# A change to a kernel

A Trainium2 kernel in raw Bass. Each change is traced through the code before it is run; then its result is given, and at the end why.

## The inputs

From the reference program:

~~~python
kernel_name = 'mk_macaron_d1_jaxref_r4_24a286'
~~~

The reference program's inputs, by name, type and shape:

~~~text
L0_attn_x: float32 [2, 2048, 256]
L0_attn_Wq: float32 [256, 256]
L0_attn_bq: float32 [256]
L0_attn_Wk: float32 [256, 256]
L0_attn_bk: float32 [256]
L0_attn_Wv: float32 [256, 256]
L0_attn_bv: float32 [256]
L0_attn_Wo: float32 [256, 256]
L0_attn_bo: float32 [256]
L0_ffn_gate_w: float32 [16, 256]
L0_ffn_Wg: float32 [16, 512, 256]
L0_ffn_Wu: float32 [16, 512, 256]
L0_ffn_Wd: float32 [16, 256, 512]
L0_ffn_Ws_g: float32 [512, 256]
L0_ffn_Ws_u: float32 [512, 256]
L0_ffn_Ws_d: float32 [256, 512]
~~~

## The kernel

This version passes the check below. Parts that the changes do not touch are left out, as marked.

~~~python
from contextlib import ExitStack
import numpy as np
B, S, D = 2, 2048, 256
N = B * S
P = 128
NT = N // P
TPB = S // P
NQ = NT // 4
E, F = 16, 512
CAP = S * 2 // E
H, HD = 16, 16
VW = HD + 1
DC = D // P
FC = F // P
ROW = D + E
WQ = 16
EPS = 1e-5
# ... lines 18 to 23 stand in the diff
        self.sem, self.by, self.base, self.total = sem, by, 0, 0
    def part(self, ins, amount):
        ins.then_inc(self.sem, amount)
        self.total += amount
    def done(self, ins):
        self.part(ins, self.by)
# ... lines 30 to 32 left out
    def at(self, n):
        return self.sem, self.base + n * self.by
    def wait(self, eng, n):
        if n > 0:
            eng.wait_ge(*self.at(n))
class Steps:
    def __init__(self, sem, names):
        self.sem, self.names, self.K = sem, names, len(names)
        self.at = {n: k for k, n in enumerate(names)}
# ... lines 42 to 46 left out
    def wait(self, eng, name, i, d=0):
        v = self.value(name, i, d)
        if isinstance(v, int) and v <= 0:
            return
        eng.wait_ge(self.sem, v)
    def done(self, ins, name):
        assert self.names[self.next] == name, (self.names[self.next], name)
        self.next = (self.next + 1) % self.K
        ins.then_inc(self.sem, 1)
    def skip(self, eng, i, names):
        first = self.at[names[0]]
# ... lines 58 to 71 left out
class Program:
    def __init__(self, nc, ins, out):
        import concourse.bass as bass
        from concourse import mybir
        self.nc, self.bass, self.ins, self.out = nc, bass, ins, out
# ... lines 77 to 79 left out
        def dram(name, shape):
            return nc.dram_tensor(name, shape, self.f32, kind="Internal").ap()
        self.x1 = dram("x_after_ffn1", [N, D])
# ... lines 83 to 86 left out
    def counter(self, name, by=1):
        if name not in self.signals:
            self.signals[name] = Signal(self.own.sem(name), by)
        return self.signals[name]
    def region(self, st, name, size):
        at = self.nc.sbuf_base + -self.nc.sbuf_base % 32
        st.sb(name, [P, size // 4])
        assert self.nc.sbuf_base == at + size
        return lambda n_, shape, dt, off=0: self.nc.alloc_sbuf_tensor_at(
            f"{name}_{n_}_{self.nc.next_id()}", shape, dt, offset=at + off)
    def settle(self, eng):
        eng.sem_inc(self.settled, 1)
    def scope(self):
# ... lines 100 to 102 left out
        st.sb = lambda name, shape, dt=self.f32: st.enter_context(nc.sbuf_tensor(tag + name, shape, dt))
        st.ps = lambda name, shape, dt=self.f32: st.enter_context(nc.psum_tensor(tag + name, shape, dt))
# ... lines 105 to 107 left out
    def load_stack(self, eng, dst, a, head, sem):
        tab, ds = self.qk[a], self.bass.ds
        for lo, n in ((0, 2 * HD), (2 * HD, HD)) if a == 0 else ((0, HD), (HD, 2 * HD)):
            eng.dma_start(dst[lo:lo + n, :].bitcast(self.f32), tab[ds(head * (2 * HD), n), :]).then_inc(sem, 16)
    def product3(self, pe, out, w_hi, w_lo, x_hi, x_lo, start, stop):
        pe.matmul(out, w_hi, x_hi, start=start, stop=False)
        pe.matmul(out, w_hi, x_lo, start=False, stop=False)
        return pe.matmul(out, w_lo, x_hi, start=False, stop=stop)
    def load_constants(self, st):
        nc, ALU = self.nc, self.ALU
        self.ident = st.sb("ident", [P, P])
# ... lines 119 to 122 left out
        route = st.sb("route", [P, P + G + 8 + 1 + B * E + P])
# ... lines 124 to 127 left out
        self.pick = route[:, P + G + 9:P + G + 9 + B * E]
        self.same_expert = route[:, P + G + 9 + B * E:]
        self.bits = st.sb("bits", [P, NBITS], self.i32)
        self.powers = st.sb("powers", [P, NBITS])
        self.gate = st.sb("gate", [P, DC, 7 * 2 * E], self.f32r)
        self.eps = st.sb("eps", [P, 1])
        self.tile_of = st.sb("tile_of", [P, TPB, E], self.bf16)
        self.settled = st.sem("settled")
# ... lines 136 to 141 stand in the diff
            @blk.sync
            def _(sp):
                def load_x(q):
                    self.counter(f"x{q}", 16).done(sp.dma_start(self.first_x[:, q, :, :], self.ins["x"].rearrange("(q t p) d -> q p t d", t=4, p=P)[q]))
                load_x(0)
                sp.dma_start(self.ident[:, :], self.ins["c_ident"]).then_inc(s_id, 16)
                sp.dma_start(raw[:, :], self.ins["c_masks"]).then_inc(s_in, 16)
                sp.dma_start(self.bits[:, :], self.ins["c_bits"]).then_inc(s_in, 16)
                sp.dma_start(gate[:, :, :], self.ins["gate_wT"].rearrange("(c p) e -> p c e", p=P)).then_inc(s_gate, 16)
                sp.dma_start(route[:, :], self.ins["c_route"]).then_inc(s_id, 16)
                for q in range(1, EARLY):
# ... lines 153 to 159 left out
            def _(dve):
# ... lines 161 to 164 left out
                for k, m in enumerate((self.tri, self.ones)):
                    dve.tensor_copy(m[:, :], raw[:, k * P:(k + 1) * P])
# ... lines 167 to 169 left out
                at = 3 * 2 * E
                dve.tensor_copy(self.gate[:, :, at:at + E], gate[:, :, :]).then_inc(s_cast, 1)
                dve.wait_ge(s_cast, 2)
# ... lines 173 to 179 stand in the diff
        KN = 6
        with self.scope() as t, nc.Block() as blk:
            KB = 1024
            region = lambda name, size: self.region(t, name, size)
            columns_at = [region(f"columns{h}", 32 * KB) for h in range(2)]
# ... lines 185 to 187 left out
            XT = [columns_at[h]("XT", [P, J, DC, W], f32r) for h in range(2)]
            wts = [weights_at[k]("wts", [P, 6, DC * F], f32r) for k in range(2)]
            xn_all = weights_at[0]("xn", [P, KN, 4, D], f32)
            hT = [hidden_at(f"hT{h}", [P, 2, FC, W], f32r, 16 * KB * h) for h in range(2)]
            assert first == 0 or self.x_at == hidden_base
            xq_all = hidden_at("xq", [P, J, 4, D], f32)
            raw = [t.sb("raw_g", [P, DC, F]), t.sb("raw_u", [P, DC, F]), t.sb("raw_d", [P, FC, D])]
            gl, hf = t.sb("gl", [P, 2, W]), t.sb("hf", [P, 2, W])
            eo = t.sb("eo", [P, 2, 4, D])
            xr = t.sb("xr", [P, 2, 4, ROW])
            wt = t.sb("wt", [P, 2, 4])
# ... lines 199 to 202 left out
            std, rstd, shift = (t.sb(n_, [P, 2, 4]) for n_ in ("std", "rstd", "shift"))
# ... lines 204 to 207 left out
            pD = t.ps("pD", [P, 2, 2, D])
            pX, pC = t.ps("pX", [P, W]), t.ps("pC", [P, W])
# ... lines 210 to 218 left out
            xq = lambda q: (self.first_x if q < first else xq_all)[:, q, :, :]
            xn = lambda q: xn_all[:, q % KN, :, :]
            def weight(k, w, h):
                return wts[k][:, 2 * w + h, :].rearrange("p (c f) -> p c f", c=FC if w == 2 else DC)
            slot = lambda s: 1 if s < J else s % 2
            column = lambda s: s if s < J else s % 2
            sig = self.counter
            s_x = [sig(f"x{q}", 16) for q in range(J)]
            s_raw = [sig(f"raw{w}", 16) for w in range(3)]
            s_stored = [sig(f"stored{k}", 16) for k in range(KN)]
            s_scores = sig("scores_stored", 16 * 4 * B)
            s_res = [sig(f"res{k}", 16) for k in range(2)]
            s_so = [sig(f"shared_out{k}", 16) for k in range(2)]
            s_rows = [sig(f"gathered{k}", 64) for k in range(2)]
            s_sc = [sig(f"scattered{k}", 64) for k in range(2)]
            s_lg, s_lgT = sig("pe_lg"), sig("act_lgT")
            s_LT, s_L, s_turned, s_T, s_G, s_U, s_D, s_tot, s_rpe = (sig("pe_" + n_) for n_ in
                ("LT", "L", "rows", "T", "G", "U", "D", "tot", "route"))
            s_std, s_xn, s_xh, s_ex, s_gelu, s_hh, s_wh = (sig("act_" + n_) for n_ in
                ("std", "xn", "xh", "ex", "gelu", "hh", "wh"))
            s_st6, s_mv, s_rstd, s_shift, s_xl, s_soft, s_rowed, s_mul, s_hl, s_ev, s_wl, s_wt, s_dif, s_cnt, s_v, s_go, s_hot, s_idx = (
# ... lines 240 to 245 stand in the diff
            G = P // WQ
            NG = E // G
            FAR, ROUND = 4096.0, float(3 << 22)
            diag = t.sb("diag", [P, B * E])
            thr, need = t.sb("thr", [P, B, E]), t.sb("need", [P, B, E])
            gt, eq, sel = (t.sb(n_, [P, B, TPB, E], bf16) for n_ in ("gt", "eq", "sel"))
            hi, lo = t.sb("hi", [P, B * TE], bf16), t.sb("lo", [P, B * TE], bf16)
# ... lines 253 to 256 left out
            fits = spare[:, 1, 0:B * TE].rearrange("p (b t e) -> p b t e", b=B, e=E)
# ... lines 258 to 379 left out
            tv, xv, ov = quads(self.table[:, 0:D]), quads(x), quads(out)
# ... lines 381 to 387 left out
            def _(sp):
                def load_x(q):
                    s_x[q].done(sp.dma_start(xq(q), xv[q]))
                def load_weight(e, w):
                    s_wl.wait(sp, 3 * (e - 1) + w + 1)
# ... lines 393 to 404 left out
                for w in range(3):
                    s_wls.wait(sp, w + 1)
                    s_raw[w].done(sp.dma_start(raw[w][:, :, :], expert_src[w][0]))
                with nc.allow_non_contiguous_dma(reason="64-byte rows"):
                    for b in range(B):
                        for j in range(4):
                            s_scores.part(sp.dma_start(self.table[:, D:ROW].rearrange("(b j t p) e -> b j p t e", b=B, t=4, p=P)[b][j],
# ... lines 412 to 415 left out
                    load_weight(1, w)
                for d in range(4, J):
                    load_residual(d)
# ... lines 419 to 424 stand in the diff
                    t_.wait_ge(*s_xn.at(q + 1))
                    s_xh.wait(t_, 2 * (q - 1))
                    s_xl.wait(t_, 2 * (q - 1))
                    for j in range(4):
                        for c in range(DC):
                            m = t_.transpose(pT(q, c)[:, j * P:(j + 1) * P], xn(q)[:, j, c * P:(c + 1) * P], self.ident[:, :])
                    s_LT.done(m)
                def logits(q):
                    t_.wait_ge(*s_xl.at(2 * (q + 1)))
                    b, r = q // 4, q % 4
                    for c in range(DC):
                        for h in range(2):
                            m = t_.matmul(pL(b), self.gate[:, c, (3 - r) * 2 * E:(3 - r) * 2 * E + P], XT[h][:, q, c, :],
                                          start=(r, c, h) == (0, 0, 0), stop=(r, c, h) == (3, DC - 1, 1))
# ... lines 439 to 444 left out
                def side(s, h):
                    if h == "l":
                        turn_logits(1)
                    if (s, h) in search:
                        s_cnt.wait(t_, search[s, h] + 1)
                        s_tot.done(t_.matmul(pC[:, 0:1], self.same_expert[:, :], cnt[:, :], start=True, stop=True))
                    for step in route_pe.get((s, h), []):
                        step(t_)
                def gu(s, f, hook={}):
                    i = s - 1
                    n, k, col = 4 * i + f, slot(i), column(i)
                    if f == 0:
# ... lines 457 to 459 left out
                        else:
                            s_wl.wait(t_, 3 * (i - J) + 2)
                    for w, (ps, user, by) in enumerate(((pG, s_gelu, s_G), (pU, s_mul, s_U))):
                        user.wait(t_, n - 1)
                        for c in range(DC):
                            cols = slice(f * P, (f + 1) * P)
                            m = self.product3(t_, ps(f % 2), weight(k, w, 0)[:, c, cols], weight(k, w, 1)[:, c, cols],
                                              XT[0][:, col, c, :], XT[1][:, col, c, :], c == 0, c == DC - 1)
                            if c == DC - 1:
# ... lines 469 to 501 stand in the diff
                    if item > J:
                        s_xl.wait(t_, 2 * (item - 1) + c + 1)
                    for q in range(4):
                        m = t_.transpose(turned(c)[:, q * P:(q + 1) * P], xr[:, item % 2, q, c * P:(c + 1) * P], self.ident[:, :])
                    s_T.done(m)
# ... lines 507 to 513 left out
                for s in range(1, J + 1):
                    gu(s, 0, {(0, 1): "a"} if s > 1 else {(0, 0): "l"})
                    gu(s, 1, {(0, 1): "b"} if s > 1 else {})
                    if s == 1:
                        t_.wait_ge(*s_soft.at(B))
                        for j in range(4):
                            m = t_.transpose(pX[:, j * P:(j + 1) * P], scores[:, j, :, :, :].rearrange("p b t e -> p (b t e)"),
                                             self.ident[:, :])
# ... lines 522 to 531 left out
                turn(J, 0)
                turn(J, 1)
                for s in range(J + 1, NI + 2):
                    if s <= NI:
                        gu(s, 0)
                        gu(s, 1)
# ... lines 538 to 544 stand in the diff
                        gu(s, 2)
                        gu(s, 3)
            @blk.scalar
            def _(a):
                def deviation(q):
                    a.wait_ge(*s_mv.at(q + 1))
                    s_rstd.wait(a, q - 1)
                    s_std.done(a.activation(std[:, q % 2, :], mv[:, q % 2, :, 1], ACT.Sqrt, bias=self.eps[:, :]))
                def normalize(q):
# ... lines 554 to 557 left out
                    for j in range(4):
                        m = a.activation(xn(q)[:, j, :], xq(q)[:, j, :], ACT.Identity, bias=shift[:, q % 2, j:j + 1],
                                         scale=rstd[:, q % 2, j:j + 1])
                    s_xn.done(m)
                def columns(q):
                    a.wait_ge(*s_LT.at(q + 1))
                    for c in range(DC):
                        s_xh.done(a.activation(XT[0][:, q, c, :], pT(q, c), ACT.Copy))
                def gathered(item):
                    s_U.wait(a, 4 * (item - 1))
                    for c in range(DC):
                        s_T.wait(a, 2 * (item - J) + c + 1)
# ... lines 570 to 578 left out
                def hidden(s, f):
# ... lines 580 to 585 left out
                    if f == 0:
                        s_D.wait(a, 2 * (i - 1))
                    s_hh.done(a.activation(hT[0][:, i % 2, f, :], hf[:, f % 2, :], ACT.Copy))
                def split(item, w):
                    s_raw[w].wait(a, item - J + 2)
# ... lines 591 to 594 left out
                    elif w < 2:
                        s_U.wait(a, 4 * (item - 1))
                    else:
                        s_D.wait(a, 2 * (item - 1))
# ... lines 599 to 615 left out
                a.wait_ge(*s_xn.at(J))
# ... lines 617 to 632 left out
            def _(v):
                def statistics(q):
                    v.wait_ge(*s_x[q].at(1))
# ... lines 636 to 640 left out
                    s_std.wait(v, q - 1)
# ... lines 642 to 646 left out
                def scale(q):
                    v.wait_ge(*s_std.at(q + 1))
                    s_xn.wait(v, q - 1)
# ... lines 650 to 653 left out
                def low_columns(q):
                    for c in range(DC):
                        v.wait_ge(*s_xh.at(2 * q + c + 1))
# ... lines 657 to 679 left out
                def side(s, h):
                    n = search.get((s, h))
                    if n is not None:
                        if n == 0:
                            link(v, v.tensor_copy(cand[:, :], self.bits[:, 0:1]))
                        else:
                            decide(n - 1)
                        s_cnt.done(v.tensor_scalar(ge[:, :], rows[:, :, :].rearrange("p j k -> p (j k)"), cand[:, :].bitcast(f32),
                                                   None, ALU.is_ge, ALU.add, accum_out=cnt[:, :]))
                        if n + 1 < NBITS:
                            link(v, v.tensor_tensor(either[:, :], cand[:, :], self.bits[:, n + 1:n + 2], ALU.bitwise_or))
                    elif hooks.index((s, h)) == NBITS if (s, h) in hooks else False:
                        decide(NBITS - 1)
                    for step in route_dve.get((s, h), []):
                        step(v)
                def mul(s, f):
# ... lines 696 to 699 left out
                    s_hl.wait(v, n - 1)
# ... lines 701 to 705 left out
                def gathered(item):
                    for c in range(DC):
                        v.wait_ge(*s_xh.at(2 * item + c + 1))
                        s_xl.done(v.tensor_tensor(XT[1][:, column(item), c, :], turned(c),
                                                  XT[0][:, column(item), c, :].bitcast(f32), ALU.subtract))
                def evacuate(s, h):
                    d = s - 2
                    k = d % 2
                    if h == 0:
                        if d < J:
                            v.wait_ge(*s_res[k].at(d // 2 + 1))
                        else:
                            s_so[k].wait(v, J // 2)
                            s_sc[k].wait(v, (d - J) // 2)
                            s_wt.wait(v, d - J + 1)
                    v.wait_ge(*s_D.at(2 * d + h + 1))
                    for r in range(2):
                        q = 2 * h + r
                        if d < J:
                            m = v.scalar_tensor_tensor(eo[:, k, q, :], pD[:, h, r, :], 0.5, eo[:, k, q, :], ALU.mult, ALU.add)
# ... lines 726 to 731 stand in the diff
                    s_wt.done(v.tensor_copy(wt[:, item % 2, :].unsqueeze(1), col))
                def split(item, w):
                    s_wh.wait(v, 3 * (item - J + 1) + w + 1)
                    split_lo(v, slot(item), w, s_wl)
# ... lines 736 to 779 left out
                side(J + 1, "a")
# ... lines 781 to 787 left out
                for s in range(J + 1, NI + 2):
                    if s < NI:
                        split(s, 0)
                    if s <= NI:
                        mul(s, 0)
                        mul(s, 1)
                        low(s, 0)
                        low(s, 1)
# ... lines 796 to 802 stand in the diff
                        gate_weights(s)
                        split(s, 2)
                    if s <= NI:
# ... lines 806 to 810 left out
            def _(g):
                def gather(item):
                    k, e = item % 2, item - J
                    if e >= 2:
                        s_T.wait(g, 2 * (e - 1))
                        s_wt.wait(g, e - 1)
                    self.settle(g)
                    rows_ = idx[:, e, :, :].rearrange("p b h -> p (b h)")
                    for q in range(4):
                        s_rows[k].part(g.indirect_dma_start(xr[:, k, q, :], None, self.table[:, :],
                                                            bass.IndirectOffsetOnAxis(rows_[:, q:q + 1], 0)), 16)
                def scatter(item):
                    k, e = item % 2, item - J
                    if e == 0:
                        for n_ in range(2):
                            s_so[n_].wait(g, J // 2)
                    else:
# ... lines 828 to 834 stand in the diff
                                                          None, compute_op=ALU.add), 16)
                for q in range(J):
                    g.wait_ge(*s_xn.at(q + 1))
                    if q >= KN:
                        s_stored[q % KN].wait(g, 1)
                    s_stored[q % KN].done(g.dma_start(tv[q], xn(q)))
                    if 3 <= q <= 5:
                        s_wh.wait(g, q - 2)
                        split_lo(g, 1, q - 3, s_wls)
                for d in range(J):
                    g.wait_ge(*s_ev.at(2 * (d + 1)))
                    s_so[d % 2].done(g.dma_start(ov[d], eo[:, d % 2, :, :]))
# ... lines 847 to 852 left out
                        gather(J + 1)
                for s in range(J + 1, NI + 2):
                    if J + 1 < s + 1 < NI and s > J:
# ... lines 856 to 863 stand in the diff
        nc, ALU, ACT, bass, AX = self.nc, self.ALU, self.ACT, self.bass, self.AX
        f32, f32r, bf16, sig = self.f32, self.f32r, self.bf16, self.counter
# ... lines 866 to 872 stand in the diff
            xq = t.sb("xq", [P, 3, 4, D])
            xn = t.sb("xn", [P, 2, 4, D])
            st6, mv = t.sb("st6", [P, 2, 4, 6]), t.sb("mv", [P, 2, 4, 2])
            std, rstd, shift = (t.sb(n_, [P, 2, 4]) for n_ in ("std", "rstd", "shift"))
            xT = [self.sk_at(f"xT{h}", [P, 2, DC, W], f32r, (16 + 8 * h) * 1024) for h in range(2)]
            turn_pair = self.sq_at("turns", [P, 2, 4, W], f32, 16 * 1024)
            turn_last = self.rows_at("turns", [P, 4, W], f32, 24 * 1024)
            turns = [turn_pair[:, 0, :, :], turn_pair[:, 1, :, :], turn_last[:, :, :]]
            half = [self.rows_at(f"half{h}", [P, KS, 2, W], f32r, 12 * 1024 * h) for h in range(2)]
            squares = t.sb("squares", [P, 4, W], bf16)
# ... lines 883 to 885 left out
            pX = t.ps("pX", [P, DC, W])
            pQ = t.ps("pQ", [P, 3, W])
            pV = t.ps("pV", [P, 2, 2, D])
# ... lines 889 to 899 stand in the diff
            def _(sp):
                def load(q):
                    s_xn.wait(sp, q - 2)
                    s_x[q % 3].done(sp.dma_start(xq[:, q % 3, :, :], xv[q]))
                def store(n):
                    q, a_ = n // 2, n % 2
                    sp.wait_ge(*s_lo.at(n + 1))
                    bb, cc = q // (J // B), q % (J // B)
                    for part in range(2):
                        for u in range(2):
# ... lines 910 to 922 stand in the diff
                for q in range(J):
                    if q + 3 < J:
                        load(q + 3)
# ... lines 926 to 932 left out
            def _(t_):
                def turn(q):
                    t_.wait_ge(*s_xn.at(q + 1))
                    for c in range(DC):
                        s_xl.wait(t_, 2 * (q - 1) + c + 1)
                        for j in range(4):
                            m = t_.transpose(pX[:, c, j * P:(j + 1) * P], xn[:, q % 2, j, c * P:(c + 1) * P], self.ident[:, :])
                        s_T.done(m)
                def rows(n):
                    q, k = n // 4, n % 4
                    t_.wait_ge(*s_xl.at(2 * (q + 1)))
                    t_.wait_ge(*s_wl.at(1))
                    s_sq.wait(t_, n - 2)
                    for c in range(DC):
                        cols = slice(k * P, (k + 1) * P)
                        m = self.product3(t_, pQ[:, n % 3, :], w[0][:, c, cols], w[1][:, c, cols],
                                          xT[0][:, q % 2, c, :], xT[1][:, q % 2, c, :], c == 0, c == DC - 1)
                    s_Q.done(m)
                def values(q):
                    for r in range(2):
                        s_ve.wait(t_, 2 * (q - 1) + r + 1)
                        for j in range(2):
                            tok = slice((2 * r + j) * P, (2 * r + j + 1) * P)
                            for c in range(DC):
                                m = self.product3(t_, pV[:, r, j, :], xT[0][:, q % 2, c, tok], xT[1][:, q % 2, c, tok],
                                                  w[0][:, c, 2 * D:], w[1][:, c, 2 * D:], c == 0, c == DC - 1)
                        s_V.done(m)
                def norms(q):
                    t_.wait_ge(*s_sq.at(4 * (q + 1)))
                    s_norm.wait(t_, q // 2)
                    for a_ in range(2):
                        at = 64 * a_ + 32 * (q % 2)
# ... lines 965 to 971 stand in the diff
                    if q >= 1:
                        norms(q - 1)
                    rows(4 * q + 1)
                    if q + 1 < J:
                        turn(q + 1)
# ... lines 977 to 981 left out
                s_tt.done(t_.transpose(pN[0:1, 0:P], top[:, :], self.ident[:, :]))
            @blk.scalar
            def _(a):
                def deviation(q):
                    a.wait_ge(*s_mv.at(q + 1))
                    s_rstd.wait(a, q - 1)
                    s_std.done(a.activation(std[:, q % 2, :], mv[:, q % 2, :, 1], ACT.Sqrt, bias=self.eps[:, :]))
                def normalize(q):
                    a.wait_ge(*s_shift.at(q + 1))
                    s_T.wait(a, 2 * (q - 1))
# ... lines 992 to 997 stand in the diff
                    for c in range(DC):
                        a.wait_ge(*s_T.at(2 * q + c + 1))
                        s_xh.done(a.activation(xT[0][:, q % 2, c, :], pX[:, c, :], ACT.Copy))
# ... lines 1001 to 1007 stand in the diff
                    self.s_rows[n % KS].wait(a, n // KS)
                    s_hi.done(a.activation(half[0][:, n % KS, :, :], turns[n % 3][:, 0:2, :], ACT.Copy))
                def value(q):
                    for r in range(2):
                        a.wait_ge(*s_V.at(2 * q + r + 1))
                        dst = self.vres[:, 4 * q + 2 * r:4 * q + 2 * r + 2, 0:H * VW].rearrange("p t (h w) -> p t h w", w=VW)
                        a.wait_ge(*s_clear.at(2))
                        for j in range(2):
# ... lines 1016 to 1027 stand in the diff
                    if q >= 1:
                        high(2 * q - 1)
                    if q + 2 < J:
                        deviation(q + 2)
                    if q + 1 < J:
                        columns(q + 1)
# ... lines 1034 to 1036 left out
                    if q + 2 < J:
                        normalize(q + 2)
                    value(q)
                high(2 * J - 1)
# ... lines 1041 to 1049 stand in the diff
                    s_std.wait(v, q - 1)
                    s_shift.wait(v, q - 1)
                    self.settle(v)
                    for j in range(4):
                        m = v.bn_aggr(mv[:, q % 2, j, :], st6[:, q % 2, j, :])
                    s_mv.done(m)
                def scale(q):
                    v.wait_ge(*s_std.at(q + 1))
                    s_xn.wait(v, q - 1)
                    s_rstd.done(v.reciprocal(rstd[:, q % 2, :], std[:, q % 2, :]))
                    v.wait_ge(*s_rstd.at(q + 1))
                    s_shift.done(v.scalar_tensor_tensor(shift[:, q % 2, :], mv[:, q % 2, :, 0], -1.0, rstd[:, q % 2, :],
                                                        ALU.mult, ALU.mult))
                def low_columns(q):
                    for c in range(DC):
                        v.wait_ge(*s_xh.at(2 * q + c + 1))
                        s_xl.done(v.tensor_tensor(xT[1][:, q % 2, c, :], pX[:, c, :], xT[0][:, q % 2, c, :].bitcast(f32), ALU.subtract))
# ... lines 1067 to 1073 stand in the diff
                        m = v.scalar_tensor_tensor(turns[k][:, to, :], pQ[:, n % 3, :], bias[:, n % 4:n % 4 + 1],
                                                   trig[:, cs, at:at + W], ALU.add, ALU.mult)
                    s_turn.done(m)
                def largest(q):
# ... lines 1078 to 1081 left out
                with nc.allow_low_precision(reason="zeros and ones"):
                    s_set.done(v.tensor_reduce(head_of[:, 0:H], self.ident[:, :].rearrange("p (h w) -> p h w", w=HD // 2), AX.X, ALU.add))
# ... lines 1084 to 1107 left out
                s_flag.done(v.tensor_tensor(prod[:, :], best[:, 0:1], best[:, 1:2], ALU.mult))
# ... lines 1109 to 1111 left out
            @blk.gpsimd
            def _(g):
                s_clear.done(g.memset(zero[:, :], 0.0))
# ... lines 1115 to 1120 stand in the diff
                def turned(n):
                    k = n % 3
                    g.wait_ge(*s_turn.at(2 * (n + 1)))
                    g.tensor_tensor(turns[k][:, 0, :], turns[k][:, 0, :], turns[k][:, 2, :], ALU.subtract)
                    s_y.done(g.tensor_tensor(turns[k][:, 1, :], turns[k][:, 1, :], turns[k][:, 3, :], ALU.add))
                def low(n):
                    g.wait_ge(*s_hi.at(n + 1))
                    s_lo.done(g.tensor_tensor(half[1][:, n % KS, :, :], turns[n % 3][:, 0:2, :],
                                              half[0][:, n % KS, :, :].bitcast(f32), ALU.subtract))
                for n in range(2 * J):
                    turned(n)
# ... lines 1132 to 1137 stand in the diff
        OFF = S - P
        with self.scope() as t, nc.Block() as blk:
            qa, ka = t.sb("qa", [KR, S], self.f32r), t.sb("ka", [KR, S], self.f32r)
            qc = t.sb("qc", [KR, P], self.f32r)
            mask = t.sb("mask", [P, OFF + S], self.bf16)
            ident = t.sb("ident", [P, P], self.bf16)
            mx = t.sb("mx", [P, TPB])
            halves = t.sb("halves", [TPB, 2, P], self.f32r)
            pS = t.ps("pS", [P, S])
# ... lines 1147 to 1149 left out
            dve_h = t.steps("dve_head", ["hi", "lo"])
            pe_h = t.steps("pe_head", ["turned"])
            s_ld, s_st, s_go = t.sem("load"), t.sem("store"), t.sem("go")
            s_mask, s_ident = t.sem("mask"), t.sem("ident")
# ... lines 1154 to 1162 left out
            def _(sp):
                def run(sp):
                    for n in range(3):
                        self.s_rows[n].wait(sp, (2 * NQ - n + 2) // 3)
                    def head(h):
# ... lines 1168 to 1170 left out
                        dve_h.wait(sp, "lo", h)
# ... lines 1172 to 1177 left out
            def _(g):
                def run(g):
                    g.memset(mask[:, :], 0.0).then_inc(s_mask, 1)
                    g.wait_ge(s_mask, 1)
                    g.affine_select(out=mask[:, :], in_=mask[:, :], compare_op=ALU.is_ge, fill=NEG, base=OFF,
                                    pattern=[[-1, OFF + S]], channel_multiplier=1).then_inc(s_mask, 1)
                guarded(g, run)
            @blk.vector
            def _(v):
                def run(v):
                    v.tensor_copy(ident[:, :], self.ident[:, :]).then_inc(s_ident, 1)
                    v.sem_inc(s_go, 1)
                    def head(h):
# ... lines 1191 to 1201 left out
                        dve_h.done(v.tensor_scalar(halves[:, 0, :], pM[:, 0:P], -1.0, None, ALU.mult), "hi")
                        dve_h.wait(v, "hi", h)
# ... lines 1204 to 1239 left out
        k, pair, at = g % 2, hh // 2, 64 * (hh % 2) + 3 * HD
        head = g * 4 + hh
        self.s_ld[k][pair].part(sp.dma_start(self.sq[at:at + 2, k, pair, :].bitcast(self.f32), self.shift[head]), 16)
    def attention(self, x, out):
        nc, ALU, ACT, bass = self.nc, self.ALU, self.ACT, self.bass
        f32, f32r, sig = self.f32, self.f32r, self.counter
# ... lines 1246 to 1250 left out
        RING = 3
        with self.scope() as t, nc.Block() as blk:
            sq, sk, vres = self.sq, self.sk, self.vres
# ... lines 1254 to 1263 left out
            raw = turned_at("raw", [P, DC, D], f32)
# ... lines 1265 to 1300 left out
            first = {j: min(n for n, i_ in enumerate(items) if i_[0] == j) for j in range(len(blocks))}
# ... lines 1302 to 1306 left out
            slot, piece_at, split_at = [], {}, {}
            spent, w, free = 0, 0, 0
            while len(slot) < len(items):
# ... lines 1310 to 1322 left out
                waits = len(slot) < len(items) and known[len(slot)] <= w
# ... lines 1324 to 1342 left out
            s_w, s_b = sig("attn_w", 16), sig("attn_bias", 16)
# ... lines 1344 to 1349 left out
            s_copy, s_rs, s_y, s_yq, s_free, s_yT, s_wh, s_xb = (sig("attn_dve_" + n_) for n_ in
# ... lines 1351 to 1392 left out
            def _(t_):
# ... lines 1394 to 1403 left out
                def scores(u):
                    kind, a_, b_ = units[u]
                    s_exp.wait(t_, u - RING + 1)
                    to = pS[:, u % RING, :, :]
# ... lines 1408 to 1444 left out
                def project(m_, c, r):
                    t_.wait_ge(*s_wh.at(2))
                    k, n_ = split_no[m_, c], place[m_, c, r]
                    t_.wait_ge(*s_yT.at(2 * k + 2 + 2 * (k == len(quads) - 1 and r)))
                    if (m_, c, r) in late:
                        t_.wait_ge(*s_exp.at(NU))
                        to = at_end(m_, c, r)
                    else:
                        s_free.wait(t_, n_)
                        to = pT[:, :]
# ... lines 1455 to 1474 left out
            def _(a):
                for u, (kind, a_, b_) in enumerate(units):
                    a.wait_ge(*s_S.at(u + 1))
                    if kind == "pair":
# ... lines 1479 to 1482 left out
                        to = pr[:, at:at + 2, :]
                    else:
                        if a_ >= 2:
                            s_O.wait(a, max(item_no[a_ - 2, "cut", c] for c in ((1, 3), (1, 3), (2,))[b_]) + 1)
                        to = prs[:, a_ % 2, 2 * b_:2 * b_ + 2, :]
# ... lines 1488 to 1503 left out
            def _(v):
                blocks_of = lambda a_: a_.rearrange("p (k d) -> p k d", d=2 * HD)
                flat = lambda a_: a_.rearrange("p k d -> p (k d)")
                def turn(j, part=slice(0, 512)):
                    v.wait_ge(*s_O.at(final[j] + 1))
                    s_y.wait(v, j)
                    s_copy.done(v.transpose(tO[:, part], pO[:, part]))
# ... lines 1511 to 1524 left out
                def split(m, c, part=slice(0, 512), again=0):
# ... lines 1526 to 1529 left out
                    v.wait_ge(*s_y.at(last_of(m, c) + 1 + again))
# ... lines 1531 to 1549 left out
                for n in range(NW):
                    if n == 60:
                        v.wait_ge(*s_w.at(1))
                        s_wh.done(v.tensor_copy(wo[0][:, :, :], raw[:, :, :]))
                        v.wait_ge(*s_wh.at(1))
# ... lines 1555 to 1576 left out
    def attn(self, x, out):
        sig = self.counter
        with self.scope() as st:
            self.unsafe = st.sb("unsafe", [1, 1], self.i32)
            self.sq_at, self.sk_at = (self.region(st, n_, 32 * 1024) for n_ in ("sq", "sk"))
            self.sq = self.sq_at("rows", [P, 2, 2, S], self.f32r)
            self.sk = self.sk_at("rows", [P, 2, 2, S], self.f32r)
            self.s_clear = sig("pool_clear")
            self.vres = st.sb("vres", [P, NT, H * VW + 16])
            self.rows_at = self.region(st, "rows", 32 * 1024)
            self.s_rows = [sig(f"rows_stored{k}", 64) for k in range(3)]
            self.s_ld = [[sig(f"loaded{k}{pair}", 16 * 10) for pair in range(2)] for k in range(2)]
            self.projections(st, x)
            self.exact_shift()
            self.attention(x, out)
def build(nc, ins, out):
    prog = Program(nc, ins, out)
# ... lines 1594 to 1600 stand in the diff
    a = {k: np.asarray(v) for k, v in inputs.items()}
    p = np.arange(P)
    same = (p[:, None] % E == p[None, :] % E) & (p[:, None] // (P // B) == p[None, :] // (P // B))
    masks = np.concatenate([p[:, None] <= p[None, :], np.ones((P, P))], 1).astype(np.float32)
    be = np.arange(B * E)
    pick = p[:, None] == ((be // E) * (P // B) + be % E)[None, :]
# ... lines 1607 to 1609 left out
    ang = (np.arange(1, S + 1, dtype=np.float32)[:, None] * theta[None, :]).astype(np.float64)
    rope = np.stack([np.cos(ang), np.sin(ang)]).astype(np.float32)
    HF = HD // 2
    by_half = lambda w: w.reshape(H, 2, HF, -1).transpose(1, 0, 2, 3).reshape(D, -1)
    t = lambda w: np.ascontiguousarray(w.T)
    te = lambda w: np.ascontiguousarray(np.transpose(w, (0, 2, 1)))
    return {
# ... lines 1617 to 1629 left out
        "c_rope": np.ascontiguousarray(np.tile(rope.transpose(2, 0, 1), (H, 1, 1))),
    }
def kernel(**inputs):
# ... lines 1633 to 1637 left out
    ins = {n: nc.dram_tensor(n, a.shape, mybir.dt.from_np(a.dtype), kind="ExternalInput").ap()
# ... lines 1639 to 1643 left out
~~~

## The check

Each version is built for the chip and then run in the instruction-level simulator with its race detector on. The run must end, and the outputs must be finite and agree with the reference within bounds. A version can fail by a data race, a semaphore race, a deadlock, NaN or inf, wrong values, a read of memory that it has not written, or a refusal by the build. The simulator fills memory that was never written with NaN and refuses most reads of bytes that still belong to an earlier tile.

## Change 1, to the kernel above

~~~diff
--- before.py
+++ after.py
@@ -18,6 +18,7 @@
 SAFE_NORMS = 14000.0
 XQ_AT = 112 * 1024
 EARLY = 2
+QKV_AT = 216 * 1024
 NBITS = 30
 class Signal:
     def __init__(self, sem, by):
@@ -136,6 +137,7 @@
         at = nc.sbuf_base + -nc.sbuf_base % 32 + XQ_AT
         self.first_x = nc.alloc_sbuf_tensor_at("first_x", [P, EARLY, 4, D], self.f32, offset=at)
         self.x_at = at
+        self.qkv_raw = nc.alloc_sbuf_tensor_at("qkv_raw", [P, DC, 3 * D], self.f32, offset=QKV_AT)
         with self.scope() as t, nc.Block() as blk:
             raw, gate = t.sb("raw", [P, 2 * P]), t.sb("gate_raw", [P, DC, E])
             s_in, s_id, s_gate, s_cast = t.sem("in"), t.sem("ident"), t.sem("gate_in"), t.sem("cast")
@@ -173,7 +175,7 @@
                 dve.tensor_tensor(self.gate[:, :, at + E:at + 2 * E], gate[:, :, :], self.gate[:, :, at:at + E].bitcast(self.f32),
                                   ALU.subtract).then_inc(s_cast, 1)
                 dve.wait_ge(s_cast, 3)
-    def ffn(self, x, out, first=0):
+    def ffn(self, x, out, first=0, following=None):
         nc, ALU, ACT, AX, bass = self.nc, self.ALU, self.ACT, self.AX, self.bass
         f32, f32r, bf16 = self.f32, self.f32r, self.bf16
         J, NI, W = NQ, NQ + E, 4 * P
@@ -240,6 +242,8 @@
                 sig("dve_" + n_) for n_ in ("stats", "mv", "rstd", "shift", "xl", "soft", "rows", "mul", "hl", "ev", "wl", "wt",
                                             "dif", "cnt", "route", "go", "hot", "idx"))
             s_wls = sig("pool_wl")
+            s_Dq, s_evq = sig("pe_last_D"), sig("dve_last_ev")
+            own_bank = lambda q: (pD[:, 0, 0, :], pX[:, 0:D], pD[:, 1, 0, :], pC[:, 0:D])[q]
             hooks = [(1, h) for h in "cfg"] + [(s, h) for s in range(2, J + 1) for h in "abcdefg"]
             search = {at: n for n, at in enumerate(hooks[:NBITS])}
             TE = TPB * E
@@ -419,6 +423,10 @@
                 for e in range(2, E):
                     for w in range(3):
                         load_weight(e, w)
+                if following:
+                    following(sp)
+                for k in range(2):
+                    s_sc[k].wait(sp, E // 2)
             @blk.tensor
             def _(t_):
                 def turn_x(q):
@@ -469,33 +477,41 @@
                                 by.done(m)
                             if (w, c) in hook:
                                 side(s, hook[w, c])
+                def rows_down(d, q, c, to):
+                    k = slot(d)
+                    rows_ = slice(q * P, (q + 1) * P)
+                    return self.product3(t_, to, hT[0][:, d % 2, c, rows_], hT[1][:, d % 2, c, rows_],
+                                         weight(k, 2, 0)[:, c, :], weight(k, 2, 1)[:, c, :], c == 0, c == FC - 1)
                 def down(s, h, hook={}):
                     d = s - 2
-                    k = slot(d)
-                    last = d == NI - 1
-                    early = [(q, c) for q in (0, 2) for c in range(FC - 1)] if last else []
                     if h == 0:
-                        t_.wait_ge(*s_hl.at(4 * d + (FC - 1 if last else FC)))
+                        t_.wait_ge(*s_hl.at(4 * (d + 1)))
                         if d < J:
                             t_.wait_ge(*s_wls.at(3))
                         else:
                             s_wl.wait(t_, 3 * (d - J) + 3)
                         if d == 0:
                             t_.wait_ge(*s_soft.at(B))
-                    s_ev.wait(t_, 2 * (d - 1) + (2 if last else h + 1))
-                    order = [(q, c) for q in (2 * h, 2 * h + 1) for c in range(FC) if (q, c) not in early]
-                    if h == 0:
-                        order = early + order
-                    for q, c in order:
-                        if last and (q, c) == (0, FC - 1):
-                            t_.wait_ge(*s_hl.at(4 * (d + 1)))
-                        rows_ = slice(q * P, (q + 1) * P)
-                        m = self.product3(t_, pD[:, q // 2, q % 2, :], hT[0][:, d % 2, c, rows_], hT[1][:, d % 2, c, rows_],
-                                          weight(k, 2, 0)[:, c, :], weight(k, 2, 1)[:, c, :], c == 0, c == FC - 1)
-                        if (q, c) == (2 * h + 1, FC - 1):
-                            s_D.done(m)
-                        if (q, c) in hook:
-                            side(s, hook[q, c])
+                    s_ev.wait(t_, 2 * (d - 1) + h + 1)
+                    for q in (2 * h, 2 * h + 1):
+                        for c in range(FC):
+                            m = rows_down(d, q, c, pD[:, q // 2, q % 2, :])
+                            if (q, c) == (2 * h + 1, FC - 1):
+                                s_D.done(m)
+                            if (q, c) in hook:
+                                side(s, hook[q, c])
+                def last_down(d):
+                    t_.wait_ge(*s_hl.at(4 * d + FC - 1))
+                    s_wl.wait(t_, 3 * (d - J) + 3)
+                    s_ev.wait(t_, 2 * d)
+                    for q in range(2):
+                        for c in range(FC - 1):
+                            rows_down(d, q, c, own_bank(q))
+                    t_.wait_ge(*s_hl.at(4 * (d + 1)))
+                    for q in range(4):
+                        for c in range(FC - 1 if q < 2 else 0, FC):
+                            m = rows_down(d, q, c, own_bank(q))
+                        s_Dq.done(m)
                 def turn(item, c):
                     if c == 0:
                         s_rows[item % 2].wait(t_, (item - J) // 2 + 1)
@@ -538,7 +554,9 @@
                     if s < NI:
                         turn(s, 0)
                         turn(s, 1)
-                    if s > J + 1:
+                    if s > NI:
+                        last_down(NI - 1)
+                    elif s > J + 1:
                         down(s, 0)
                         down(s, 1)
                     if s <= NI:
@@ -726,6 +744,14 @@
                         else:
                             m = v.tensor_scalar(eo[:, k, q, :], pD[:, h, r, :], wt[:, k, q:q + 1], 0.5, ALU.mult, ALU.mult)
                     s_ev.done(m)
+                def evacuate_last(d):
+                    k = d % 2
+                    s_sc[k].wait(v, (d - J) // 2)
+                    s_wt.wait(v, d - J + 1)
+                    for q in range(4):
+                        v.wait_ge(*s_Dq.at(q + 1))
+                        s_evq.done(v.tensor_scalar(eo[:, k, q, :], own_bank(q), wt[:, k, q:q + 1], 0.5,
+                                                   ALU.mult, ALU.mult))
                 def gate_weights(item):
                     s_ev.wait(v, 2 * (item - 1))
                     col = xr[:, item % 2, :, :].rearrange("p q w -> p w q")[:, D + item - J:D + item - J + 1, :]
@@ -796,7 +822,9 @@
                     if s < NI:
                         gathered(s)
                         split(s, 1)
-                    if s > J + 1:
+                    if s > NI:
+                        evacuate_last(NI - 1)
+                    elif s > J + 1:
                         evacuate(s, 0)
                         evacuate(s, 1)
                     if s < NI:
@@ -828,7 +856,10 @@
                         s_sc[1 - k].wait(g, (e - 1) // 2 + 1)
                     rows_ = idx[:, e, :, :].rearrange("p b h -> p (b h)")
                     for q in range(4):
-                        if q % 2 == 0:
+                        if item == NI - 1:
+                            g.wait_ge(*s_evq.at(q + 1))
+                            self.settle(g)
+                        elif q % 2 == 0:
                             g.wait_ge(*s_ev.at(2 * item + q // 2 + 1))
                             self.settle(g)
                         s_sc[k].part(g.indirect_dma_start(out, bass.IndirectOffsetOnAxis(rows_[:, q:q + 1], 0), eo[:, k, q, :],
@@ -856,8 +887,6 @@
                         gather(s + 1)
                     if s > J + 1:
                         scatter(s - 2)
-                for k in range(2):
-                    s_sc[k].wait(g, E // 2)
         for made in self.signals.values():
             made.base = made.total
     def projections(self, st, x):
@@ -866,7 +895,7 @@
         J, W, KS = NQ, 4 * P, 3
         with self.scope() as t, nc.Block() as blk:
             w = [t.sb(f"w{h}", [P, DC, 3 * D], f32r) for h in range(2)]
-            raw = t.sb("raw", [P, DC, 3 * D])
+            raw = self.qkv_raw
             trig = t.sb("trig", [P, 2, S])
             bias = t.sb("bias", [P, 4])
             head_of = t.sb("head_of", [P, 32], bf16)
@@ -889,11 +918,13 @@
             pN = t.ps("pN", [P, W])
             s_x = [sig(f"proj_x{k}", 16) for k in range(3)]
             s_w, s_c, s_zero = sig("proj_w", 16), sig("proj_const", 16), sig("proj_zero", 16)
+            s_x0, s_n0 = sig("proj_x_first", 16), sig("proj_act_first")
+            s_trig = [sig(f"proj_trig{k}", 16) for k in range(S // W)]
             s_T, s_Q, s_V, s_N, s_tt = (sig("proj_pe_" + n_) for n_ in ("T", "Q", "V", "N", "top"))
-            s_wh, s_std, s_xn, s_xh, s_sq, s_hi, s_ve = (sig("proj_act_" + n_) for n_ in ("wh", "std", "xn", "xh", "sq", "hi", "v"))
+            s_std, s_xn, s_xh, s_sq, s_hi, s_ve = (sig("proj_act_" + n_) for n_ in ("std", "xn", "xh", "sq", "hi", "v"))
             s_set, s_st6, s_mv, s_rstd, s_shift, s_xl, s_turn, s_norm, s_top, s_flag = (
                 sig("proj_dve_" + n_) for n_ in ("set", "stats", "mv", "rstd", "shift", "xl", "turn", "norm", "top", "flag"))
-            s_wl, s_y, s_lo = (sig("proj_pool_" + n_) for n_ in ("wl", "y", "lo"))
+            s_wh, s_wl, s_y, s_lo = (sig("proj_pool_" + n_) for n_ in ("wh", "wl", "y", "lo"))
             s_clear = self.s_clear
             xv = x.rearrange("(q t p) d -> q p t d", t=4, p=P)
             @blk.sync
@@ -910,13 +941,14 @@
                             dst = self.qk[a_].rearrange("(b h r u f) s -> b r u h f s", b=B, r=2, u=2, f=HD // 2)[bb][part][u]
                             self.s_rows[n % KS].part(sp.dma_start(dst[:, :, cc * W:(cc + 1) * W],
                                                                   half[part][:, n % KS, u, :].bitcast(f32)), 16)
-                load(0)
-                s_w.done(sp.dma_start(raw[:, :, 0:2 * D], self.ins["WqkT"].rearrange("(c p) f -> p c f", p=P)))
-                s_w.done(sp.dma_start(raw[:, :, 2 * D:], self.ins["WvT"].rearrange("(c p) f -> p c f", p=P)))
-                load(1)
+                for j in range(4):
+                    s_x0.done(sp.dma_start(xq[:, 0, j, :], xv[0][:, j, :]))
                 s_c.done(sp.dma_start(bias[:, :], self.ins["b_rows"]))
-                s_c.done(sp.dma_start(trig[:, :, :], self.ins["c_rope"]))
-                load(2)
+                for k in range(S // W):
+                    if k < 2:
+                        load(k + 1)
+                    part = slice(k * W, (k + 1) * W)
+                    s_trig[k].done(sp.dma_start(trig[:, :, part], self.ins["c_rope"][:, :, part]))
                 sp.wait_ge(*s_clear.at(1))
                 s_zero.done(sp.dma_start(self.shift.rearrange("h c (k s) -> h (c k) s", s=512),
                                          zero[:, :].unsqueeze(1).to_broadcast([B * H, 2 * S // 512, 512])))
@@ -965,7 +997,12 @@
                         for u in range(2):
                             m = t_.matmul(pN[at:at + 32, :], head_of[:, :], squares[:, 2 * a_ + u, :], start=u == 0, stop=u == 1)
                     s_N.done(m)
-                turn(0)
+                for j in range(4):
+                    t_.wait_ge(*(s_n0.at(j + 1) if j < 3 else s_xn.at(1)))
+                    for c in range(DC):
+                        m = t_.transpose(pX[:, c, j * P:(j + 1) * P], xn[:, 0, j, c * P:(c + 1) * P], self.ident[:, :])
+                        if j == 3:
+                            s_T.done(m)
                 t_.wait_ge(*s_set.at(2))
                 for q in range(J):
                     rows(4 * q)
@@ -992,6 +1029,8 @@
                     for j in range(4):
                         m = a.activation(xn[:, q % 2, j, :], xq[:, q % 3, j, :], ACT.Identity, bias=shift[:, q % 2, j:j + 1],
                                          scale=rstd[:, q % 2, j:j + 1])
+                        if q == 0 and j < 3:
+                            s_n0.done(m)
                     s_xn.done(m)
                 def columns(q):
                     s_V.wait(a, 2 * (q - 1))
@@ -1001,7 +1040,7 @@
                 def square(n):
                     a.wait_ge(*s_turn.at(n + 1))
                     s_N.wait(a, n // 4)
-                    a.wait_ge(*s_c.at(2))
+                    a.wait_ge(*s_c.at(1))
                     s_sq.done(a.activation(squares[:, n % 4, :], pQ[:, n % 3, :], ACT.Square, bias=bias[:, n % 4:n % 4 + 1]))
                 def high(n):
                     a.wait_ge(*s_y.at(n + 1))
@@ -1016,12 +1055,10 @@
                             m = a.activation(dst[:, j, :, 0:HD], pV[:, r, j, :].rearrange("p (h w) -> p h w", w=HD), ACT.Copy)
                         s_ve.done(m)
                 deviation(0)
-                a.wait_ge(*s_w.at(2))
-                s_wh.done(a.activation(w[0][:, :, :], raw[:, :, :], ACT.Copy))
                 normalize(0)
                 deviation(1)
+                columns(0)
                 normalize(1)
-                columns(0)
                 for q in range(J):
                     square(4 * q)
                     square(4 * q + 1)
@@ -1041,9 +1078,12 @@
             @blk.vector
             def _(v):
                 def statistics(q):
-                    s_x[q % 3].wait(v, q // 3 + 1)
+                    if q > 0:
+                        s_x[q % 3].wait(v, q // 3 + (q % 3 > 0))
                     s_mv.wait(v, q - 1)
                     for j in range(4):
+                        if q == 0:
+                            v.wait_ge(*s_x0.at(j + 1))
                         m = v.bn_stats(st6[:, q % 2, j, :], xq[:, q % 3, j, :])
                     s_st6.done(m)
                     v.wait_ge(*s_st6.at(q + 1))
@@ -1067,7 +1107,9 @@
                 def rotate(n):
                     q, u, k = n // 4, n % 2, n // 2 % 3
                     v.wait_ge(*s_Q.at(n + 1))
-                    v.wait_ge(*s_c.at(2))
+                    v.wait_ge(*s_c.at(1))
+                    if n < 4 * (S // W):
+                        v.wait_ge(*s_trig[q].at(1))
                     s_lo.wait(v, n // 2 - 2)
                     at = (q % (J // B)) * W
                     for to, cs in ((u, 0), (3 - u, 1)):
@@ -1115,6 +1157,8 @@
                 g.memset(self.vres[:, :, H * VW:], 0.0)
                 heads = self.vres[:, :, 0:H * VW].rearrange("p t (h w) -> p t h w", w=VW)
                 s_clear.done(g.memset(heads[:, :, :, HD:HD + 1], 1.0))
+                g.wait_ge(*s_w.at(0))
+                s_wh.done(g.tensor_copy(w[0][:, :, :], raw[:, :, :]))
                 g.wait_ge(*s_wh.at(1))
                 s_wl.done(g.tensor_tensor(w[1][:, :, :], raw[:, :, :], w[0][:, :, :].bitcast(f32), ALU.subtract))
                 s_clear.done(g.memset(self.sk[:, 0, :, :].bitcast(f32), 1.0))
@@ -1132,6 +1176,10 @@
                     if n >= 1:
                         low(n - 1)
                 low(2 * J - 1)
+    def load_projection_weights(self, sp):
+        s_w = self.counter("proj_w", 16)
+        s_w.done(sp.dma_start(self.qkv_raw[:, :, 0:2 * D], self.ins["WqkT"].rearrange("(c p) f -> p c f", p=P)))
+        s_w.done(sp.dma_start(self.qkv_raw[:, :, 2 * D:], self.ins["WvT"].rearrange("(c p) f -> p c f", p=P)))
     def exact_shift(self):
         nc, ALU, ACT, bass, AX = self.nc, self.ALU, self.ACT, self.bass, self.AX
         KR, NEG = 3 * HD, -1e30
@@ -1594,7 +1642,7 @@
     with prog.scope() as st:
         prog.own, prog.signals = st, {}
         prog.load_constants(st)
-        prog.ffn(ins["x"], prog.x1, first=EARLY)
+        prog.ffn(ins["x"], prog.x1, first=EARLY, following=prog.load_projection_weights)
         prog.attn(prog.x1, prog.x2)
         prog.ffn(prog.x2, out)
 def layout(inputs):
~~~

### Trace

1. The hunks, in order.
 - Constant `QKV_AT`; new fixed tensor `qkv_raw` at byte 221184, [P, 2, 768] f32.
 - `ffn` takes `following`; new counters `s_Dq`, `s_evq`; `own_bank` over pD, pX, pC.
 - sp runs `following(sp)` and takes over the final `s_sc` waits from g.
 - PE: `down` split into `rows_down`, `down`, `last_down`; DVE `evacuate_last`; pool `scatter` waits on `s_evq` for the last item.
 - Projections: `raw` becomes `qkv_raw`; new `s_x0`, `s_n0`, `s_trig[k]`; `s_wh` moves from ACT to pool.
 - sp: the first load becomes four DMAs; trig becomes four DMAs.
 - PE: the first turn goes by row tile. ACT: `s_n0` marks, the weight copy gone, `columns(0)` before `normalize(1)`. DVE: `statistics` and `rotate` get new waits. Pool: the weight copy.
 - `load_projection_weights` added; `build` passes it.

2. Does `qkv_raw` fit, and who writes it? It takes 2 * 768 * 4 = 6144 bytes, so 221184 to 227328, below 224 KiB = 229376. Whether FFN tensors reach 221184 depends on omitted allocations. The large printed ones are columns 64 KiB, weights 48, hidden 32, raw 12, gl and hf 8, eo 8, xr 8.5, about 180.5 KiB before smaller ones, constants and omitted ones; the total cannot be formed. Writers: two DMAs, columns 0:512 and 512:768, which cover the tensor.

3. Does the pool wait for both weight DMAs? `s_w = self.counter("proj_w", 16)` makes the counter in the first ffn, and two `done` calls bring total to 32. The end of ffn sets `made.base = made.total`, so base is 32. `g.wait_ge(*s_w.at(0))` waits for 32, the full sum of both. It closes. Then `s_wh.done(g.tensor_copy(w[0]...))`, `g.wait_ge(*s_wh.at(1))`, then the subtraction into w[1]; PE `rows` waits `s_wl.at(1)`, which comes after both. `values` follows `rows` on the in-order PE.

4. The moved `s_sc` waits: E // 2 = 8 items per slot, 64 each. sp now waits for 512 on both slots, after issuing `following`. The scatters need nothing from sp after that point, so no cycle arises.

5. Last item: NI = 24, d = 23, k = 1. `last_down` waits `s_hl` 4*23+3 = 95, `s_wl` 3*15+3 = 48, `s_ev` 46. Evacuations 0..22 give 46 increments of `s_ev`, so the wait can be met. q = 0 goes to pD[:,0,0], q = 1 to pX, q = 2 to pD[:,1,0], q = 3 to pC: four banks, since pD's h stride is 2 * 256 * 4 = 2 KiB. q = 0 and q = 1 hold open groups at once in different banks, so one's `start` does not clear the other's bits. Each starts at c = 0 and ends at c = 3.

6. Could pX or pC still have readers? `turned(c)` is omitted, but the last `turn(23, ·)` is at s = 23, its DVE readers are marked by `s_xl`, and PE's waits for gu(24) are partly omitted. `s_ev.wait(t_, 46)` also passes only after DVE's evacuate(24 - 1), which in the printed DVE order follows `gathered(23)`. This closes pX and pC for DVE; ACT's copies precede through `s_xh`.

7. `evacuate_last`: `s_sc[1].wait` (23-8)//2 = 7, `s_wt` 16, then `s_Dq` 1..4, each on its own bank, while PE writes the next bank. The scatter waits `s_evq.at(q+1)` per q. Counts match: four done, four waited.

8. Projections, x counters. Loads 1..7 go to s_x[1], s_x[2], s_x[0], s_x[1], s_x[2], s_x[0], s_x[1]. `q // 3 + (q % 3 > 0)` gives 1, 1, 1, 2, 2, 2, 3 for q = 1..7. All agree with the loads, and `load` still waits `s_xn` q - 2.

9. trig: four DMAs on four counters; `rotate` for n < 16 waits `s_trig[q]`, q = 0..3, columns q*512; later q are covered by earlier waits of the same engine. `s_c` now gets one DMA, and `at(1)` is its full 16. No sharing there.

10. First tile, `s_x0`. sp issues `for j in range(4): s_x0.done(sp.dma_start(xq[:, 0, j, :], xv[0][:, j, :]))`, four DMAs with no wait between, each adding 16 to one semaphore; the total is 64. DVE does `v.wait_ge(*s_x0.at(j + 1))`: 16, 32, 48, 64, and after the first wait reads xq[:, 0, 0, :]. Can 16 be reached by anything but DMA 0? Each DMA spans 128 partitions, so k = 16 and each SDMA engine adds 1 as its own share lands. An engine that is ahead can finish its shares of DMA 0 and DMA 1, adding 2, while another engine has added 0. The sum can thus be 16 with some partitions of row tile 0 not landed.

11. Does the single SP queue close that? The Trainium skill on DMA engines states that two DMAs in flight sharing one semaphore let a wait for 16·(k+1) pass before DMA k has fully landed, and that one semaphore per in-flight slot is needed. Per-engine ring order does not join the 16 engines. Only the last wait, 64, is sound. The other loads keep to one counter per slot in flight (`x{q}`, `proj_x{k}`, `proj_trig{k}`), so nothing else in the code orders the partial waits 16, 32 and 48. This stays open: those waits can be met by increments from different DMAs, and `bn_stats` may read bytes still being written.

12. PE first turn: `s_n0` 1..3, then `s_xn` 1; ACT increments in order, once per activation. `s_T` gets two marks at j = 3, matching `columns(0)` waits 1 and 2. ACT's `columns(0)` before `normalize(1)` needs only PE's transposes of tile 0, which need only `normalize(0)`, already issued. No cycle. pX is fresh, so no earlier reader is missed.

13. Weighing: waits, counts and banks of the last-item change close; `qkv_raw` space rests on unseen allocations and gives no printed overlap. The one printed fault is `s_x0`, present on every run because the four DMAs are issued back to back. The forecast is that the race detector objects to the waits on `s_x0`, as a semaphore race rather than as a plain unordered read, since the read is nominally behind a wait whose value several DMAs can supply.

Verdict before the run: it fails with a semaphore race (chance of passing: 12 in 100).

### Result

The version failed with a semaphore race.

~~~text
SemaphoreRace: DVE (I-7590) waits for semaphore $184 49_proj_x_first >= 16, which can be met by SP (I-6485) (incremented it to 16) and also by SP (I-6488) (incremented it to 64): on hardware the wait may pass after either.
~~~

## Trying a fix

Steps 10 and 11 found it. `$184 49_proj_x_first` is `s_x0`; DVE I-7590 is its wait for 16, and SP I-6485 and I-6488 are the first and fourth row-tile loads, counting to 16 and 64. Each load needs its own counter, which keeps `bn_stats` starting per row tile.

~~~diff
--- before.py
+++ after.py
@@ -919,5 +919,5 @@
             s_x = [sig(f"proj_x{k}", 16) for k in range(3)]
             s_w, s_c, s_zero = sig("proj_w", 16), sig("proj_const", 16), sig("proj_zero", 16)
-            s_x0, s_n0 = sig("proj_x_first", 16), sig("proj_act_first")
+            s_x0, s_n0 = [sig(f"proj_x_first{j}", 16) for j in range(4)], sig("proj_act_first")
             s_trig = [sig(f"proj_trig{k}", 16) for k in range(S // W)]
             s_T, s_Q, s_V, s_N, s_tt = (sig("proj_pe_" + n_) for n_ in ("T", "Q", "V", "N", "top"))
@@ -943,5 +943,5 @@
                                                                   half[part][:, n % KS, u, :].bitcast(f32)), 16)
                 for j in range(4):
-                    s_x0.done(sp.dma_start(xq[:, 0, j, :], xv[0][:, j, :]))
+                    s_x0[j].done(sp.dma_start(xq[:, 0, j, :], xv[0][:, j, :]))
                 s_c.done(sp.dma_start(bias[:, :], self.ins["b_rows"]))
                 for k in range(S // W):
@@ -1084,5 +1084,5 @@
                     for j in range(4):
                         if q == 0:
-                            v.wait_ge(*s_x0.at(j + 1))
+                            v.wait_ge(*s_x0[j].at(1))
                         m = v.bn_stats(st6[:, q % 2, j, :], xq[:, q % 3, j, :])
                     s_st6.done(m)
~~~

Each of the four counters now receives one DMA, so a wait for 16 can be met only by the row tile that `bn_stats` reads next. The patch takes three more semaphores, and the omitted allocations hide the total. A second fault behind the first is possible, for example around `qkv_raw` or the last item, but the printed counts there close. Chance of passing: 84 in 100.

The patched version passed the check.

The pass confirms that one counter per row tile clears the race (the patched version was not run on a chip). It cures the fault: each wait for 16 now counts a single DMA, and DVE still starts on the first row tile before the others are waited for. Three more semaphores are spent. No run tested the change's other hunks alone.

## Why change 1 failed

The deciding rule is on the Trainium skill's DMA page: with DMAs in flight on one semaphore, a partial wait can pass on a later DMA's engine completions. Nothing ordered the later three after the wait or after the first. Before the change, one DMA on `s_x[0]` loaded tile 0, so its wait covered every DMA then in flight on that semaphore; the next one there, `load(3)`, first waits on `s_xn`, which comes after that wait. By the same page a chip could be harmed too: `bn_stats` could read stale partitions (not run).

The trace in hindsight. The forecast was right, and steps 10 and 11 decided it.

Step 6 names too early a point in "evacuate(24 - 1)": `d = s - 2`, so the wait for 46 needs d = 22, which is evacuate(24); evacuate(23) brings `s_ev` only to 44. The order after `gathered(23)` still holds.

Step 11 is false in "The other loads keep to one counter per slot in flight": `proj_w` takes two DMAs in flight, and is safe because its wait is the whole sum, 32.

Steps 2 and 6 rested partly on left-out lines. The patched version keeps `qkv_raw` and the last-item banks unchanged, so the check accepts both.

To carry over. When one load is split into several DMAs so that a consumer can start on the first piece, check that each piece waited for separately has its own semaphore, or that the later DMAs on a shared one are ordered after the wait or after the increments it counts. With all the pieces in flight at once on one semaphore, only the wait for the whole sum is sound.
